# A change to a kernel

A Trainium2 kernel in raw Bass. Each change is traced through the code before it is run; then its result is given, and at the end why.

## The inputs

From the reference program:

~~~python
kernel_name = 'mk_gps_d1_gnn_r8_08c565'
~~~

The reference program's inputs, by name, type and shape:

~~~text
x: float32 [6250, 256]
src: int32 [100000]
dst: int32 [100000]
edge_attr_64: float32 [100000, 64]
node_vec1: float32 [6250, 1]
L0_gnn_W_self: float32 [256, 256]
L0_gnn_W_func: float32 [256, 256]
L0_gnn_W_att: float32 [1, 576]
L0_mix_Wq: float32 [256, 256]
L0_mix_bq: float32 [256]
L0_mix_Wk: float32 [256, 256]
L0_mix_bk: float32 [256]
L0_mix_Wv: float32 [256, 256]
L0_mix_bv: float32 [256]
L0_mix_Wo: float32 [256, 256]
L0_mix_bo: float32 [256]
L0_mix_W1: float32 [256, 1024]
L0_mix_b1: float32 [1024]
L0_mix_W2: float32 [1024, 256]
L0_mix_b2: float32 [256]
L0_mix_ln1_g: float32 [256]
L0_mix_ln1_b: float32 [256]
L0_mix_ln2_g: float32 [256]
L0_mix_ln2_b: float32 [256]
L0_ffn_router_w1: float32 [256, 128]
L0_ffn_router_b1: float32 [128]
L0_ffn_router_w2: float32 [128, 6]
L0_ffn_router_b2: float32 [6]
L0_ffn_expert_w1: float32 [6, 256, 256]
L0_ffn_expert_b1: float32 [6, 256]
L0_ffn_expert_w2: float32 [6, 256, 256]
L0_ffn_expert_b2: float32 [6, 256]
L0_ffn_expert_w3: float32 [6, 256, 256]
L0_ffn_expert_b3: float32 [6, 256]
~~~

## The kernel

This version passes the check below. Parts that the changes do not touch are left out, as marked.

~~~python
from contextlib import ExitStack
import concourse.bass as bass
from concourse import mybir
F32 = mybir.dt.float32
I32 = mybir.dt.int32
U32 = mybir.dt.uint32
BF16 = mybir.dt.bfloat16
F32R = mybir.dt.float32r
ALU = mybir.AluOpType
ACT = mybir.ActivationFunctionType
AX = mybir.AxisListType
N, D = 6250, 256
E, ED = 100000, 64
R = 125
GROUP = 2 * R
GROUPS = N // GROUP
BLOCKS = N // R
LISTS = E // R
KEYS = 8
STEPS = 850
QS, CS = 85, 10
JH = CS // 2
LROW = CS * R
RUN = 17
# ... lines 25 to 35 stand in the diff
EXPERTS = 6
PART = 3
ZS = STEPS // GROUPS
AHEAD = 10
STOCK = 8
APART = 1e3
# ... lines 42 to 49 left out
PRODUCTS = [("blocks", 0, 0), ("blocks", 0, 1)] + [(kind, g, j) for i in range(1, GROUPS + 1) for kind, g, j in
            [("func", i - 1, 0), ("func", i - 1, 1), ("kv", i - 1, 0), ("kv", i - 1, 1)]
            + ([("index", i - 8, 0)] if 8 <= i < 12 else [])] + [("spread", k, h) for k in range(PART) for h in range(2)]
SLOT = {p: n for n, p in enumerate(PRODUCTS)}
READ_BY = {"func": "scored", "kv": "p1_phi", "index": "a_done", "blocks": "spread"}
# ... lines 55 to 63 left out
T = 128
# ... lines 65 to 71 left out
TILES = tuple((2 * GROUP * n + EXPERTS * (T - 1)) // T for n in PARTS)
# ... lines 73 to 75 left out
PART_OF = [k for k, n in enumerate(PARTS) for _ in range(n)]
TPART = [k for k, n in enumerate(TILES) for _ in range(n)]
# ... lines 78 to 88 left out
def freed(eng, sem, count):
    if not (isinstance(count, int) and count <= 0):
        eng.wait_ge(sem, count)
def repeated(eng, n, body, first=0, peeled=1):
    for i in range(first, first + peeled):
        body(i)
    with eng.Fori(first + peeled, n) as i:
        body(i)
def build(nc, x, src, dst, attr, wselfT, wfuncT, wfunc, att_nodes, att_edge, wq, wk, wv, wo, w1, w2,
# ... lines 98 to 100 left out
    with ctx:
        def sb(name, shape, dt=F32, stack=ctx):
            return stack.enter_context(nc.sbuf_tensor(name, shape, dt))
        sems = {}
        def s(name):
            if name not in sems:
                sems[name] = ctx.enter_context(nc.semaphore(name))
            return sems[name]
        xn_rows = nc.dram_tensor("xn_rows", (N, D), F32).ap()
        xnT_d = nc.dram_tensor("xnT_d", (GROUPS, 128, 2 * GROUP), F32).ap()
# ... lines 111 to 120 left out
        sorted_d = [nc.dram_tensor(f"sorted_d{p}", (n * (GROUPS - 1) * 128, D), F32).ap() for p, n in enumerate(FILLS)]
        y_d = [nc.dram_tensor(f"y_d{p}", (T * n, D), F32).ap() for p, n in enumerate(TILES)]
# ... lines 123 to 125 left out
        ident = sb("ident", [128, 128])
# ... lines 127 to 141 left out
        b1_c = sb("b1_c", [128, FC])
# ... lines 143 to 178 left out
        before = sb("before", [TABLES, 1])
        gates = sb("gates", [RUNS, TABLES + 2 + 3, RUN])
# ... lines 181 to 194 left out
        xn_in, xnT_in = w(0, [R, 2, D]), w(1, [128, 2, GROUP])
        f_self = w(1, [R, 2, D])
        n_x = [w(4 + k, [R, 2, D]) for k in range(LN)]
        n_xT = [w(k, [128, 2, GROUP]) for k in (2, 3, 0, 1)]
# ... lines 199 to 208 left out
        m_q, m_e, m_r, m_n = w(2, [128, 2, GROUP]), w(3, [128, 2, GROUP]), w(4, [128, 2, GROUP]), w(5, [128, 2, GROUP])
        m_z, m_y, m_yb, m_yT = w(6, [R, 2, D]), w(7, [R, 2, D]), w(8, [R, 2, D]), w(9, [128, 2, GROUP])
        m_h = w(10, [128, FC, GROUP], 4)
        m_z2, m_o = w(14, [R, 2, D]), w(15, [R, 2, D])
        c_x1, c_xT = [w(8, [R, 2, D]), w(9, [R, 2, D])], [w(10, [128, 2, GROUP]), w(11, [128, 2, GROUP])]
        c_rh = [w(12, [128, 2 * GROUP])[:, k * GROUP:(k + 1) * GROUP] for k in range(2)]
# ... lines 215 to 262 left out
        wo_s = sb("wo_s", [128, 2, D], stack=place)
        w1_s = sb("w1_s", [128, 2, FF], stack=place)
        w2_s = sb("w2_s", [128, FC, D], stack=place)
        kvbd = sb("kvbd", [128, 2, 128], stack=place)
        ksbd = sb("ksbd", [128, 2, 128], stack=place)
# ... lines 268 to 289 left out
        bank = [ctx.enter_context(nc.psum_tensor(f"bank{i}", [128, 512], F32)) for i in range(8)]
        def pt(b):
            return bank[b][:, 0:2 * GROUP].rearrange("p (c n) -> p c n", c=2)
        def pr_(b):
            return bank[b][0:R, :].rearrange("p (j n) -> p j n", j=2)
        def ph(b):
            return bank[b][:, :].rearrange("p (c n) -> p c n", c=2)
# ... lines 297 to 304 left out
            b = blocks_of_part(p - 1)
            z, m = k - TILE0[p] - BACK, TILES[p] - BACK
            return [] if z < 0 else [b[a] for a in range(z * len(b) // m, (z + 1) * len(b) // m)]
        def last_blocks():
            return blocks_of_part(len(PARTS) - 1)
        assert all(TILES[p] - BACK >= 2 * PARTS[p - 1] for p in range(1, len(PARTS)))
# ... lines 311 to 320 stand in the diff
        def _(sp):
            def load(sem, dst_, src_):
                sp.dma_start(dst_, src_).then_inc(s(sem), 16)
            def load_rows(sem, dst_, src_):
                for a, b in ((0, SPLIT), (SPLIT, R)):
                    sp.dma_start(dst_[a:b], src_[a:b]).then_inc(s(sem), 16)
            with nc.allow_non_contiguous_dma(reason="one index of each pair of edge tiles"):
# ... lines 328 to 362 left out
            def mix_weights(k):
                if k < 6:
                    load("w2_in", rv[:, k, :], rowvecs[k:k + 1, :].to_broadcast([R, D]))
                else:
                    to, src_ = ((wq_s[:], cols(wq)), (wo_s[:], cols(wo)), (w1_s[:], cols(w1)), (w2_s[:], cols(w2)),
                                (bv_bc[:], bkv[:, D:2 * D].to_broadcast([128, D])), (bq_c[:], bq), (b1_c[:], b1),
# ... lines 369 to 402 left out
            def relative_in(k):
                freed(sp, s("k_pe"), scored(k - 1, "s2"))
# ... lines 405 to 419 left out
            sp.wait_ge(s("kv_done"), 1)
# ... lines 421 to 436 left out
            fill_v = [t.rearrange("(g a p) d -> g p a d", a=FILLS[p], p=128) for p, t in enumerate(sorted_d)]
# ... lines 438 to 445 left out
            for i in range(GROUPS):
# ... lines 447 to 455 left out
                if i < GROUPS - 1:
                    run_in(2 * i + 3)
                    relative_in(2 * i + 3)
                    for p, n in enumerate(FILLS):
# ... lines 460 to 466 left out
            sp.wait_ge(s("m_q"), GROUPS)
# ... lines 468 to 515 left out
        def _(pool):
# ... lines 517 to 527 left out
            pool.affine_select(out=ident[:], in_=ident[:], compare_op=ALU.not_equal, fill=1.0, base=0,
# ... lines 529 to 590 left out
        def _(pe):
            def mm(o, l, r, first, last_, **kw):
                return pe.matmul(o, l, r, start=first, stop=last_, **kw)
            pe.wait_ge(s("tab_v"), 1)
            pe.wait_ge(s("consts"), 4)
            for c in range(CS):
                for k in range(KEYS):
                    last = mm(bank[1][0:QS, c:c + 1], below[:, k, c::CS], ones_p[0:LISTS // KEYS, 0:1], k == 0, k == KEYS - 1)
            last.then_inc(s("tab_ps"), 1)
            pe.wait_ge(s("w_in"), 16 * LOADS_EARLY)
            for c in range(2):
                for o in range(2):
                    last = mm(bank[0][:, 2 * c:2 * c + 2], wfunc_s[:, o, c * 128:(c + 1) * 128],
# ... lines 604 to 609 left out
            def its_bank(kind, g, j):
                return bank[ROTATION[SLOT[kind, g, j] % len(ROTATION)]]
            def bank_read(kind, g, j):
                n = SLOT[kind, g, j] - len(ROTATION)
                if n >= 0:
                    was, g0, j0 = PRODUCTS[n]
                    pe.wait_ge(s(READ_BY[was]), g0 + 1 if was == "index" else 2 * g0 + j0 + 1)
            def transposes(g):
                pe.wait_ge(s("normed"), g + 1)
                freed(pe, s("columns"), g)
                for c in range(2):
                    for j in range(2):
                        last = pe.transpose(pt(2)[:, c, j * R:(j + 1) * R], n_x[g % LN][:, j, c * 128:(c + 1) * 128],
                                            ident[0:R, 0:R])
                last.then_inc(s("turned"), 1)
            def func(g, j):
                pe.wait_ge(s("columns"), g + 1)
                bank_read("func", g, j)
                for c in range(2):
                    last = mm(its_bank("func", g, j)[0:R, 0:D + 2], n_xT[g % XB][:, c, j * R:(j + 1) * R], wfuncT_s[:, c, :],
                              c == 0, c == 1)
                last.then_inc(s("func"), 1)
            def kv_part(g, j):
                bank_read("kv", g, j)
                to = its_bank("kv", g, j)
                for c in range(2):
                    mm(to[0:R, :], n_xT[g % XB][:, c, j * R:(j + 1) * R], wkv_s[:, c, :], c == 0, False,
                       skip_group_check=True)
                last = mm(to[0:R, 0:D], ones_p[0:PART, 0:R], bk_p[:, PART, :], False, True, skip_group_check=True)
                last.then_inc(s("p1_kv"), 1)
            def kv_sum(g, j):
                pe.wait_ge(s("p1_phi"), 2 * g + j + 1)
                pe.wait_ge(s("p1_v"), 2 * g + j + 1)
                for c in range(2):
                    last = mm(bank[7][:, c * 129:(c + 1) * 129], p_phi[g % PB][:, j, c * 128:(c + 1) * 128],
                              p_v[g % PB][j][:, c, :], False, False, skip_group_check=True)
                last.then_inc(s("p1_sum"), 1)
            def index_columns(a):
                pe.wait_ge(s("l_done"), a // 2 + 1)
                bank_read("index", a, 0)
                for j in range(JH):
                    k = JH * (a % 2) + j
                    last = pe.transpose(its_bank("index", a, 0)[0:R, j * QS:(j + 1) * QS], (src_f, rel_l)[a // 2][:, k * R:(k + 1) * R],
                                        ident[0:QS, 0:QS])
                last.then_inc(s("a_ps"), 1)
            pe.wait_ge(s("v_ones"), 2 * PB + FB + 3)
            mm(bank[7][:, 0:258], zeros[:, 0:128], zeros[:, 0:258], True, False, skip_group_check=True)
            for i in range(GROUPS + 3):
# ... lines 658 to 666 left out
                if i == GROUPS + 2:
                    pe.wait_ge(s("scored"), 2 * GROUPS)
                    pe.transpose(bank[2][0:BLOCKS, 0:R], sc[:], ident[0:R, 0:R]).then_inc(s("look_ps"), 1)
# ... lines 670 to 672 left out
                if i == 0:
                    pe.wait_ge(s("tab_v"), 5)
                    for c in range(CS):
                        last = pe.transpose(its_bank("blocks", 0, c // JH)[0:BLOCKS, c % JH * QS:(c % JH + 1) * QS], blocks_oh[:, c, :],
                                            ident[0:QS, 0:QS])
                    last.then_inc(s("tab_ps"), 1)
            mm(bank[7][:, 0:258], zeros[:, 0:128], zeros[:, 0:258], False, True,
               skip_group_check=True).then_inc(s("kv_done"), 1)
            pe.wait_ge(s("spread"), 2)
            pe.wait_ge(s("s2_parts"), PART)
            for k in range(PART):
                for h in range(2):
                    bank_read("spread", k, h)
                    last = mm(its_bank("spread", k, h)[0:R, 0:JH * QS], s2_b[:, k, 0:R], spread[:, h * JH * QS:(h + 1) * JH * QS],
# ... lines 687 to 690 left out
            def queries(g):
                pe.wait_ge(s("m_xnT"), 16 * (g + 1))
                freed(pe, s("l_self"), g)
                for o in range(2):
                    for c in range(2):
                        last = mm(pt(0)[:, o, :], wq_s[:, c, o * 128:(o + 1) * 128], xnT_in[:, c, :], c == 0, c == 1)
                last.then_inc(s("m_q"), 1)
            def self_part(g):
                pe.wait_ge(s("m_qread"), 2 * (g + 1))
                pe.wait_ge(s("m_min"), 2 * (g + 1))
                for j in range(2):
                    for c in range(2):
                        last = mm(pr_(0)[:, j, :], xnT_in[:, c, j * R:(j + 1) * R], wself_s[:, c, :], c == 0, c == 1)
# ... lines 704 to 715 stand in the diff
                for j in range(2):
                    for c in range(2):
                        last = mm(pr_(1)[:, j, :], m_e[:, c, j * R:(j + 1) * R], wo_s[:, c, :], c == 0, c == 1)
# ... lines 719 to 735 stand in the diff
                    pe.wait_ge(s("m_hread"), g * 8 + 8)
                if j == 0 and h == 0:
                    freed(pe, s("m_z2"), g)
                for f in range(h * FC // 2, (h + 1) * FC // 2):
                    last = mm(pr_(7)[:, j, :], m_h[:, f, j * R:(j + 1) * R], w2_s[:, f, :], f == 0, f == FC - 1)
                if h == 1:
                    last.then_inc(s("m_d"), 1)
            def look_up(k):
                pe.wait_ge(s("k_dve"), scored(k, "oh"))
                for z in range(RUN):
                    q, c = divmod(RUN * k + z, CS)
                    last = mm(k_look[:, PART * z:PART * (z + 1)], rel_oh[0:R, z * R:z * R + 128], s2_p[:, c * QS + q, :], True, True)
                last.then_inc(s("k_pe"), 1)
            def turn_scores(k):
                pe.wait_ge(s("k_dve"), scored(k, "u1"))
                pe.transpose(k_turn, k_u[:], ident[0:R, 0:R]).then_inc(s("k_pe"), 1)
            def ends(k):
                pe.wait_ge(s("k_dve"), scored(k, "sb"))
                mm(k_ends[:, 0:RUN], k_b[:, 0:1], ident[0:RUN, 0:RUN], True, True)
                mm(k_ends[:, RUN:2 * RUN], k_b[:, R - 1:R], ident[0:RUN, 0:RUN], True, True).then_inc(s("k_pe"), 1)
            def carried(k):
                pe.wait_ge(s("k_dve"), scored(k, "row"))
                mm(k_col, k_rows[0:1, 0, :], ones_row[:, 0:1], True, True)
                mm(k_moved, ones_row[:, 0:R], k_rows[0:1, 2, :], True, True).then_inc(s("k_pe"), 1)
            def turn_back(k):
# ... lines 761 to 779 stand in the diff
                freed(pe, s("summed"), n - 1)
                mm(bank[3 + n % 2][0:R, 0:D + 1], onehot[:, n % AHEAD, :], ring[:, n % RING, 0:D + 1], True, True).then_inc(s("stepped"), 1)
            def steps(i, z0, z1):
                for z in range(z0, z1):
                    step(i * ZS + z)
            def body(i, more=True):
                steps(i, 0, 1)
                if more:
                    queries(i + 1)
# ... lines 789 to 792 left out
                if more:
                    attention(i + 1)
# ... lines 795 to 804 left out
                steps(i, 18, 20)
                down(i, 1, 0)
                steps(i, 20, 22)
                down(i, 1, 1)
                steps(i, 22, 30)
                if more:
                    turn(i + 1)
                steps(i, 30, ZS)
            pe.wait_ge(s("w2_in"), 16 * LOADS_MIX)
            pe.wait_ge(s("kvbd"), 4)
            pe.wait_ge(s("wself"), 2)
            queries(0)
            attention(0)
            project(0)
            self_part(0)
            turn(0)
            for n in range(-LEAD, 0):
                scores(n)
            for i in range(GROUPS):
                body(i, i < GROUPS - 1)
            def residual(g):
                k = g % CBUF
# ... lines 827 to 829 left out
                mm(to, ident[0:R, 0:R], c_xn[k], True, False)
                pe.wait_ge(s("c_have"), 2 * g + 2)
                mm(to, ident[0:R, 0:R], c_self[k], False, True).then_inc(s("c_gnn"), 1)
            def norm_turn(g):
                pe.wait_ge(s("normed"), GROUPS + 2 * (g + 1))
                freed(pe, s("c_xT"), g)
                for c in range(2):
                    for j in range(2):
                        last = pe.transpose(pt(1)[:, c, j * R:(j + 1) * R],
                                            accv[:, 2 * g + j, c * 128:(c + 1) * 128], ident[0:R, 0:R])
                last.then_inc(s("c_T1"), 1)
            def router(g):
                pe.wait_ge(s("c_xT"), g + 1)
                freed(pe, s("c_lg"), g - 1)
                for c in range(2):
                    last = mm(bank[3 + 4 * (g % 2)][:, 0:GROUP], rw1_s[:, c, :], c_xT[g % 2][:, c, :], c == 0, c == 1)
                last.then_inc(s("c_rh_ps"), 1)
            def logits(g):
                pe.wait_ge(s("c_rh"), g + 1)
                for j in range(2):
                    last = mm(bank[3 + 4 * (g % 2)][0:R, 256 + 8 * j:256 + 8 * j + EXPERTS],
                              c_rh[g % 2][:, j * R:(j + 1) * R], rw2_s[:], True, True)
                last.then_inc(s("c_lg_ps"), 1)
            def ranks(p):
# ... lines 854 to 856 left out
                to = bank[RANKS_IN[p]]
                mm(to[0:R, 280:280 + n], tri, r_m[:, 0:n], True, False)
                mm(to[0:R, 280:280 + n], ones, r_cum[:, 0:n], False, True)
                mm(to[0:R, 272:272 + EXPERTS], ones, r_e[:, 0, :], True, True).then_inc(s("r_ps"), 1)
# ... lines 861 to 873 left out
            def choose(k):
                p = TPART[k]
                if p not in experts:
                    pe.wait_ge(s("slots"), p + 1)
                    _, experts[p] = nc.values_load_multi_w_load_instructions(
                        te_i[:, p * EPACK:(p + 1) * EPACK], engines=[mybir.EngineType.PE], min_val=0, max_val=(1 << 24) - 1,
                        skip_runtime_bounds_check_because="seven counts of five comparisons each, packed by route_slots")
                z = k - TILE0[p]
                return bass.ds(((experts[p][z % EPACK] >> (3 * (z // EPACK))) & 7).with_bounds(min_val=0, max_val=EXPERTS - 1), 1)
            def tile_turn(k):
                pe.wait_ge(s(f"third_in{k % 3}"), 16 * (2 * AIN[k % 3] + k // 3 + 1))
                freed(pe, s("g_xT"), k)
                for c in range(2):
                    for j in range(JT):
                        last = pe.transpose(ph(0)[:, c, j * 128:(j + 1) * 128], g_x[k % 3][:, j, c * 128:(c + 1) * 128],
                                            ident[:])
                last.then_inc(s("g_T"), 1)
            def layer1(k):
# ... lines 892 to 894 left out
                for o in range(2):
                    for c in range(2):
                        last = mm(ph(2 + k % 2)[:, o, 0:T], g_w1[k % 2][:, c, o * 128:(o + 1) * 128],
                                  g_xT[k % 2][:, c, 0:T], c == 0, c == 1)
                last.then_inc(s("g_h1"), 1)
            def layer2(k):
# ... lines 901 to 903 left out
                for o in range(2):
                    for c in range(2):
                        last = mm(ph(4 + k % 2)[:, o, 0:T], g_w2[k % 2][:, c, o * 128:(o + 1) * 128],
                                  g_h1[k % 2][:, c, 0:T], c == 0, c == 1)
                last.then_inc(s("g_h2"), 1)
            def layer3(k):
# ... lines 910 to 912 left out
                for j in range(JT):
                    for c in range(2):
                        last = mm(ph(6 + k % 2)[:, j, :], g_h2[k % 2][:, c, j * 128:(j + 1) * 128],
# ... lines 916 to 934 left out
        def _(act):
            def ln_rstd(g, var_ready, ln_done, rstd_done, v, l, r):
                act.wait_ge(s(var_ready), 2 * g + 2)
                act.activation(l[:], v[:, :, 1], ACT.Ln, bias=eps_c[:]).then_inc(s(ln_done), 1)
# ... lines 939 to 941 left out
            def n_rstd(g):
                m, l, r = (mv, lnv, rstd) if g % 2 == 0 else (mv2, lnv2, rstd2)
                act.wait_ge(s("var"), 2 * g + 2)
                act.activation(l[:], m[:, :, 1], ACT.Ln, bias=eps_c[:]).then_inc(s("ln"), 1)
# ... lines 946 to 948 left out
            def n_columns(g):
# ... lines 950 to 952 left out
                act.activation(n_xT[g % XB], pt(2), ACT.Copy).then_inc(s("columns"), 1)
            def func_copy(g, j):
# ... lines 955 to 957 left out
                of = bank[ROTATION[SLOT["func", g, j] % len(ROTATION)]]
                act.activation(f_s[g % FB][:, j, 0:D], of[0:R, 0:D], ACT.Copy).then_inc(s("f_done"), 1)
                act.activation(f_s[g % FB][:, j, D + 1:D + 2], of[0:R, D:D + 1], ACT.Copy).then_inc(s("f_done"), 1)
                act.activation(sc[:, 2 * g + j:2 * g + j + 1], of[0:R, D + 1:D + 2], ACT.Copy).then_inc(s("scored"), 1)
# ... lines 962 to 965 left out
            def kv_parts(g, j):
                act.wait_ge(s("p1_kv"), 2 * g + j + 1)
                kv = bank[ROTATION[SLOT["kv", g, j] % len(ROTATION)]][0:R, :]
# ... lines 969 to 971 left out
                act.activation(p_v[g % PB][j][:, :, 0:128], kv[:, D:2 * D].rearrange("p (c n) -> p c n", c=2),
                               ACT.Copy).then_inc(s("p1_v"), 1)
                act.wait_ge(s("p1_exp"), 4 * g + 2 * j + 1)
                act.activation(kv[:, 0:D], kv[:, 0:D], ACT.Relu).then_inc(s("p1_exp"), 1)
            act.wait_ge(s("v_ones"), 2 * PB + FB + 3)
            for i in range(GROUPS + 3):
# ... lines 978 to 987 left out
                if i == 1:
                    act.wait_ge(s("tab_ps"), 3)
                    for h in range(2):
                        act.activation(spread[:, h * JH * QS:(h + 1) * JH * QS],
                                       bank[ROTATION[SLOT["blocks", 0, h]]][0:BLOCKS, 0:JH * QS], ACT.Copy).then_inc(s("spread"), 1)
            act.wait_ge(s("look_ps"), 2)
            for k in range(PART):
                for h in range(2):
                    act.activation(s2_p[:, h * JH * QS:(h + 1) * JH * QS, k],
                                   bank[ROTATION[SLOT["spread", k, h] % len(ROTATION)]][0:R, 0:JH * QS],
                                   ACT.Copy).then_inc(s("s2_spread"), 1)
            def m_queries(g):
                act.wait_ge(s("m_min"), 2 * (g + 1))
                freed(act, s("m_o_ps"), g)
                act.activation(m_e, m_q, ACT.Exp).then_inc(s("m_exp"), 1)
                freed(act, s("m_phi"), g)
                for o in range(2):
                    act.activation(m_r[:, o], pt(0)[:, o], ACT.Relu, bias=bq_c[:, o:o + 1]).then_inc(s("m_qread"), 1)
            def m_norm(g):
                ln_rstd(GROUPS + g, "var", "ln", "rstd", mv, lnv, rstd)
# ... lines 1008 to 1018 stand in the diff
            def distances(n):
                freed(act, s("stepped"), n - AHEAD + 1)
                act.activation(onehot[:, n % AHEAD, :], iota_r[:], ACT.Abs, bias=a_rel_v[:, n:n + 1], scale=-1.0).then_inc(s("far"), 1)
            def shares(n):
                k, z = divmod(n, RUN)
                if z == 0:
                    act.wait_ge(s("k_dve"), scored(k, "ap"))
                act.wait_ge(s("far"), n + 1)
                one = onehot[:, n % AHEAD, :]
                act.activation(one, one, ACT.Exp, bias=a_p[:, k % 2, z:z + 1], scale=-APART).then_inc(s("onehot"), 1)
            def rescale(k):
                act.wait_ge(s("k_dve"), scored(k, "cm"))
# ... lines 1031 to 1039 stand in the diff
                    distances(n + STOCK + 1)
                if 0 <= n + STOCK < STEPS:
                    shares(n + STOCK)
            def selections(i, z0, z1):
                for z in range(z0, z1):
                    select(i * ZS + z)
# ... lines 1046 to 1064 left out
            def self_copy(i):
                act.wait_ge(s("l_self_ps"), i + 1)
                freed(act, s("self_out"), 32 * i)
                act.activation(l_self, pr_(0), ACT.Copy).then_inc(s("l_self"), 1)
# ... lines 1069 to 1071 left out
            def clear(a, b):
                return act.activation(acc[:, a:b], zeros[0:R, 0:1].to_broadcast([R, b - a]), ACT.Copy).then_inc(s("cleared"), 1)
            m_norm(0)
            act.wait_ge(s("kv_done"), 1)
# ... lines 1076 to 1082 left out
            for n in range(-LEAD, 0):
# ... lines 1084 to 1086 left out
            def have_self(g):
# ... lines 1088 to 1090 left out
                for j in range(2):
                    act.activation(c_self[k][:, j], c_self[k][:, j], ACT.Copy,
                                   scale=have[:, 2 * g + j:2 * g + j + 1]).then_inc(s("c_have"), 1)
            def row_rstd(g):
                act.wait_ge(s("var"), 4 * GROUPS + 2 * g + 2)
                act.activation(lnv_b[:, 2 * g:2 * g + 2], mv_b[:, 2 * g:2 * g + 2, 1], ACT.Ln, bias=eps_c[:]).then_inc(s("ln"), 1)
# ... lines 1097 to 1099 left out
            def norm_copy(g):
                act.wait_ge(s("c_T1"), g + 1)
                freed(act, s("c_rh_ps"), g - 1)
                act.activation(c_xT[g % 2], pt(1), ACT.Copy).then_inc(s("c_xT"), 1)
            def router_relu(g):
                act.wait_ge(s("c_rh_ps"), g + 1)
                freed(act, s("c_lg_ps"), g - 1)
                act.activation(c_rh[g % 2], bank[3 + 4 * (g % 2)][:, 0:GROUP], ACT.Relu,
                               bias=rb1_c[:]).then_inc(s("c_rh"), 1)
# ... lines 1109 to 1130 left out
            def turned(k):
                act.wait_ge(s("g_T"), k + 1)
                freed(act, s("g_h1"), k - 1)
                act.activation(g_xT[k % 2][:, :, 0:T], ph(0)[:, :, 0:T], ACT.Copy).then_inc(s("g_xT"), 1)
            def relu1(k):
# ... lines 1136 to 1138 left out
                for o in range(2):
                    ins = act.activation(g_h1[k % 2][:, o, 0:T], ph(2 + k % 2)[:, o, 0:T], ACT.Relu,
                                         bias=eb_c[:, 0, e, o:o + 1].rearrange("p a b -> p (a b)"))
                ins.then_inc(s("g_relu1"), 1)
            def relu2(k):
# ... lines 1144 to 1146 left out
                for o in range(2):
                    ins = act.activation(g_h2[k % 2][:, o, 0:T], ph(4 + k % 2)[:, o, 0:T], ACT.Relu,
                                         bias=eb_c[:, 1, e, o:o + 1].rearrange("p a b -> p (a b)"))
                ins.then_inc(s("g_relu2"), 1)
            chosen = {}
            def act_expert(k):
                p = TPART[k]
                if p not in chosen:
                    act.wait_ge(s("slots"), p + 1)
                    _, chosen[p] = nc.values_load_multi_w_load_instructions(
                        te_i[:, p * EPACK:(p + 1) * EPACK], engines=[mybir.EngineType.Activation], min_val=0, max_val=(1 << 24) - 1,
                        skip_runtime_bounds_check_because="seven counts of five comparisons each, packed by route_slots")
# ... lines 1159 to 1173 left out
        def _(v):
# ... lines 1175 to 1186 left out
            def p1_norm(g):
# ... lines 1188 to 1190 left out
                for j in range(2):
                    ins = v.tensor_scalar(n_x[g % LN][:, j], n_x[g % LN][:, j], m[:, j, 0:1], r[:, j:j + 1], ALU.subtract,
                                          ALU.mult)
# ... lines 1194 to 1196 left out
            t.did(v.tensor_scalar(keys[:, 0, :], dlast[:], -float((R - 1) // 2), 1.0 / R, ALU.add, ALU.mult))
# ... lines 1198 to 1210 left out
            t.did(v.tensor_scalar(tabs[:, 1, :], bank[1][0:QS, 0:CS], float(LISTS - 1), None, ALU.min))
# ... lines 1212 to 1221 left out
            v.tensor_copy(wfuncT_s[:, :, D:D + 2], bank[0][:, 0:4].rearrange("p (c k) -> p c k", c=2)).then_inc(s("tab_v"), 1)
# ... lines 1223 to 1243 left out
            def p1_edges(c):
                h = c % ATTRS
                v.wait_ge(s(f"third_in{h}"), 32 * (c // ATTRS + 1))
                v.tensor_tensor(attr_s[:, h], attr_s[:, h], awe[:, None, :].to_broadcast([R, CHUNK, ED]),
                                ALU.mult).then_inc(s("attr_mul"), 1)
# ... lines 1249 to 1251 left out
            def kv_phi(g):
                for j in range(2):
                    v.wait_ge(s("p1_exp"), 4 * g + 2 * j + 2)
                    freed(v, s("p1_sum"), 2 * (g - PB) + j + 1)
                    v.scalar_tensor_tensor(p_phi[g % PB][:, j], p_exp[:, j], 1.0, bank[ROTATION[SLOT["kv", g, j] % len(ROTATION)]][0:R, 0:D], ALU.min,
# ... lines 1257 to 1270 left out
            def index_columns(a):
# ... lines 1272 to 1274 left out
                v.tensor_copy(to[:, :, j0:j0 + JH].rearrange("p q j -> p j q"),
                              bank[ROTATION[SLOT["index", a, 0] % len(ROTATION)]][0:R, 0:JH * QS].rearrange("p (j q) -> p j q", q=QS)).then_inc(s("a_done"), 1)
            def segment_starts():
# ... lines 1278 to 1280 left out
                t.did(v.tensor_scalar(reset[:, 1:LROW], reset[:, 1:LROW], -BIG, None, ALU.mult))
# ... lines 1282 to 1289 left out
            def carry_gates():
                v.wait_ge(s("pre_in"), 32)
                first, end, lst, rel, end0, lst0 = (gates[:, k, :] for k in range(TABLES + 2))
                run_on, carry, where = (gates[:, TABLES + 2 + k, :] for k in range(3))
                t.did(v.tensor_tensor(carry, first, end0, ALU.is_equal))
                t.did(v.tensor_tensor(run_on, lst, lst0, ALU.not_equal))
                t.settle()
                t.did(v.tensor_tensor(carry, carry, run_on, ALU.mult))
                t.did(v.tensor_tensor(first, first, end, ALU.is_equal))
                t.settle()
                t.did(v.tensor_tensor(first, first, carry, ALU.mult))
                t.did(v.scalar_tensor_tensor(where, rel, 1.0, carry, ALU.add, ALU.mult))
                t.settle()
                v.tensor_scalar(where, where, -1.0, None, ALU.add).then_inc(s("gates"), 1)
                v.tensor_scalar(carry, carry, BIG, -BIG, ALU.mult, ALU.add).then_inc(s("gates"), 1)
                v.tensor_scalar(run_on, first, BIG, -BIG, ALU.mult, ALU.add).then_inc(s("gates"), 1)
            def pack_blocks():
# ... lines 1307 to 1312 left out
                t.did(v.scalar_tensor_tensor(to, each[:, :, PACK:2 * PACK], 64.0, each[:, :, 0:PACK], ALU.mult, ALU.add))
                t.settle()
                t.did(v.scalar_tensor_tensor(to, each[:, :, 2 * PACK:3 * PACK], 4096.0, to, ALU.mult, ALU.add))
                t.settle()
                n = ZS - 3 * PACK
                t.did(v.scalar_tensor_tensor(to[:, :, 0:n], each[:, :, 3 * PACK:ZS], 262144.0, to[:, :, 0:n], ALU.mult, ALU.add))
# ... lines 1319 to 1363 left out
            t.did(v.tensor_copy(s2_c[:, 0, :], bank[2][0:BLOCKS, 0:R]))
# ... lines 1365 to 1368 left out
            v.wait_ge(s("kv_done"), 1)
            v.wait_ge(s("w2_in"), 16 * LOADS_MIX)
            v.wait_ge(s("consts"), CONSTS)
            for c in range(2):
                t.did(v.scalar_tensor_tensor(kvbd[:, c, :], bv_bc[:, c * 128:(c + 1) * 128],
                                             bank[7][:, c * 129 + 128:c * 129 + 129],
                                             bank[7][:, c * 129:c * 129 + 128], ALU.mult, ALU.add))
            t.settle()
            for c in range(2):
                v.tensor_tensor(kvbd[:, c, :], kvbd[:, c, :], bmask[:], ALU.mult).then_inc(s("kvbd"), 1)
                v.tensor_scalar(ksbd[:, c, :], bmask[:], bank[7][:, c * 129 + 128:c * 129 + 129], None,
                                ALU.mult).then_inc(s("kvbd"), 1)
            v.wait_ge(s("w2_in"), 16 * LOADS_MIX)
            for c in range(2):
                v.tensor_tensor(wself_s[:, c, c * 128:(c + 1) * 128], wself_s[:, c, c * 128:(c + 1) * 128], ident[:],
                                ALU.subtract).then_inc(s("wself"), 1)
            def blocks_of(i):
                _, values = nc.values_load_multi_w_load_instructions(
                    blk_pk[:, bass.ds(i * PACK, PACK)], engines=[mybir.EngineType.DVE], min_val=0, max_val=(1 << 24) - 1,
                    skip_runtime_bounds_check_because="four numbers below 64 each, packed by pack_blocks")
# ... lines 1389 to 1396 left out
            def scaled(own, z, mv_, rstd_, j):
                own.did(v.tensor_scalar(z[:, j], z[:, j], mv_[:, j, 0:1], rstd_[:, j:j + 1], ALU.subtract, ALU.mult))
            def by_row(z, to, k, op):
                return v.tensor_tensor(to, z, rv[:, k:k + 1, :].to_broadcast([R, 2, D]), op)
            def m_clip(g):
                v.wait_ge(s("m_q"), g + 1)
                freed(v, s("m_exp"), g)
                for o in range(2):
                    v.tensor_scalar(m_q[:, o], pt(0)[:, o], bq_c[:, o:o + 1], 0.0, ALU.add,
                                    ALU.min).then_inc(s("m_min"), 1)
            def m_sum(g):
# ... lines 1408 to 1410 left out
                v.tensor_tensor(m_n, m_e, m_r, ALU.add).then_inc(s("m_phi"), 1)
            def m_den(g):
                own = Own(v, s("ma_own"), 3, g)
                v.wait_ge(s("m_nd"), g + 1)
                own.did(v.tensor_scalar(m_q, pt(1), 1e-6, None, ALU.add))
                return own
            def m_inverse(own, o):
                if o == 0:
                    own.settle()
                own.did(v.reciprocal(m_q[:, o], m_q[:, o]))
            def m_quotient(own, g):
# ... lines 1422 to 1428 stand in the diff
                m_inverse(own, 1)
                m_quotient(own, g)
            def m_biased(g):
                v.wait_ge(s("m_xn"), 32 * (g + 1))
                freed(v, s("m_T"), g)
                by_row(xn_in, m_z, 0, ALU.add).then_inc(s("m_xb"), 1)
            def m_residual(g):
                v.wait_ge(s("m_xb"), g + 1)
                v.wait_ge(s("m_o_ps"), g + 1)
                v.tensor_tensor(m_z, pr_(1), m_z, ALU.add).then_inc(s("m_z"), 1)
            def m_spread(g, own, j):
                v.wait_ge(s("m_z"), g + 1)
                spread_of(own, m_z, st, j)
            def m_scaled(g, own, j):
                v.wait_ge(s("rstd"), GROUPS + g + 1)
                scaled(own, m_z, mv, rstd, j)
            def m_gained(own):
                own.settle()
                own.did(by_row(m_z, m_z, 1, ALU.mult))
            def m_normed(own):
                own.settle()
                own.end()
                by_row(m_z, m_y, 2, ALU.add).then_inc(s("m_y"), 1)
# ... lines 1452 to 1460 left out
            def m_keep(g):
                v.wait_ge(s("m_y"), g + 1)
                freed(v, s("m_z2"), g)
                by_row(m_y, m_yb, 3, ALU.add).then_inc(s("m_yb"), 1)
# ... lines 1465 to 1475 left out
            def m_gained2(own):
                own.settle()
                own.did(by_row(m_z2, m_z2, 4, ALU.mult))
# ... lines 1479 to 1485 left out
            def m_last(g, own):
                v.wait_ge(s("m_affine"), g + 1)
                own.settle()
                own.end()
                v.tensor_tensor(m_o, m_o, m_x, ALU.add).then_inc(s("m_out"), 1)
            def second_half(g):
                own = Own(v, s("mc_own"), 6, g)
                own.k = 2
                return own
            m_clip(0)
            m_sum(0)
            m_attention(0)
            m_biased(0)
            m_residual(0)
            m_affine(0)
            m_keep(0)
            v.memset(zrow, 0.0).then_inc(s("zrow"), 1)
            def one_hot(k):
                v.wait_ge(s("rel_in"), 16 * (k + 1))
                v.tensor_scalar(rel_oh[:], rel_oh[:], iota_p[:], None, ALU.is_equal).then_inc(s("k_dve"), 1)
            def of_target(k):
                v.wait_ge(s("k_pe"), scored(k, "s2"))
                v.tensor_reduce(k_u[:], k_look[0:R].rearrange("p (z k) -> p z k", k=PART), AX.X, ALU.add).then_inc(s("k_dve"), 1)
            def of_source(k):
                v.wait_ge(s("k_dve"), scored(k, "u0"))
                v.wait_ge(s(f"rows_in{k % 3}"), 16 * RUN * (k // 3 + 1))
                v.tensor_tensor(k_u[:], k_u[:], ring[:, RUN * (k % 3):RUN * (k % 3 + 1), D + 1], ALU.add).then_inc(s("k_dve"), 1)
            def of_edge(k):
                v.wait_ge(s("k_pe"), scored(k, "ut"))
                v.wait_ge(s(f"run_in{k % 2}"), 64 * (k // 2 + 1))
                v.tensor_tensor(k_e[:], k_turn, rowt[:, k % 2, 1, 0:R], ALU.add).then_inc(s("k_dve"), 1)
            def leaky(k):
                v.wait_ge(s("k_dve"), scored(k, "t"))
                v.scalar_tensor_tensor(k_e[:], k_e[:], 0.01, k_e[:], ALU.mult, ALU.max).then_inc(s("k_dve"), 1)
            def forward(k):
                v.wait_ge(s("k_dve"), scored(k, "le"))
                v.tensor_tensor_scan(k_f[:], rowt[:, k % 2, 0, 0:R], k_e[:], -BIG, ALU.add, ALU.max).then_inc(s("k_dve"), 1)
            def backward(k):
                v.wait_ge(s("k_dve"), scored(k, "sf"))
                v.tensor_tensor_scan(k_b[:, ::-1], rowt[:, k % 2, 0, R:0:-1], k_f[:, ::-1], -BIG, ALU.add, ALU.max).then_inc(s("k_dve"), 1)
            def running(k):
                v.wait_ge(s("k_pe"), scored(k, "fl"))
                here, was = k_m[:, k % 2, :], k_m[:, (k + 1) % 2, :]
                if k:
                    v.tensor_copy(here[:, 0:1], was[:, RUN:RUN + 1]).then_inc(s("k_dve"), 1)
                else:
                    v.memset(here[:, 0:1], -BIG).then_inc(s("k_dve"), 1)
                v.tensor_tensor_scan(here[:, 1:], ctab[:, k % 2, 0, :], k_ends[:, RUN:2 * RUN], was[:, RUN:RUN + 1] if k else -BIG,
                                     ALU.add, ALU.max).then_inc(s("k_dve"), 1)
            def carries(k):
                v.wait_ge(s("k_dve"), scored(k, "run"))
                was = k_m[:, k % 2, 0:RUN]
                v.tensor_tensor(k_rows[:, 0, :], was, ctab[:, k % 2, 1, :], ALU.add).then_inc(s("k_dve"), 1)
                v.tensor_tensor(k_rows[:, 1, :], k_ends[:, 0:RUN], was, ALU.max).then_inc(s("k_dve"), 1)
                v.wait_ge(s("k_dve"), scored(k, "max"))
                v.tensor_tensor(k_rows[:, 2, :], k_rows[:, 1, :], was, ALU.subtract).then_inc(s("k_dve"), 1)
            def moved(k):
                v.wait_ge(s("k_pe"), scored(k, "col"))
                v.tensor_copy(k_mi[:], k_col).then_inc(s("k_dve"), 1)
                freed(v, s("k_corr"), k)
                v.scalar_tensor_tensor(k_cm[:], frel[:, k % 2, :], iota_p[0:R], k_moved, ALU.is_equal, ALU.mult).then_inc(s("k_dve"), 1)
            def whole_max(k):
                v.wait_ge(s("k_dve"), scored(k, "mi"))
                v.tensor_tensor_scan(k_f[:], rowt[:, k % 2, 0, 0:R], k_b[:], k_mi[:], ALU.add, ALU.max).then_inc(s("k_dve"), 1)
            def below_max(k):
                v.wait_ge(s("k_dve"), scored(k, "f2"))
                v.tensor_tensor(k_e[:], k_e[:], k_f[:], ALU.subtract).then_inc(s("k_dve"), 1)
            def kept(k):
                v.wait_ge(s("k_pe"), scored(k, "pt"))
# ... lines 1555 to 1587 stand in the diff
                    k, y = divmod(n, RUN)
                    scores(n)
                    if y == 0:
                        v.wait_ge(s("k_corr"), k + 1)
                    v.wait_ge(s("stepped"), n + 1)
                    freed(v, s("summed"), n)
                    to = accv[:, bass.ds(at[z], 1), :].rearrange("p b n -> p (b n)")
                    v.scalar_tensor_tensor(to, to, corr[:, k % 2, y:y + 1], bank[3 + n % 2][0:R, 0:D + 1], ALU.mult,
# ... lines 1596 to 1677 left out
            for n in range(-LEAD, 0):
# ... lines 1679 to 1699 left out
            def rows(g):
# ... lines 1701 to 1704 left out
                for j in range(2):
                    v.scalar_tensor_tensor(c_x1[k][:, j], accv[:, 2 * g + j, 0:D], rden[:, 2 * g + j:2 * g + j + 1],
                                           pr_(2 + 2 * k)[:, j], ALU.mult, ALU.add).then_inc(s("c_r"), 1)
# ... lines 1708 to 1717 left out
            def norm(g):
                k = g % 2
                v.wait_ge(s("rstd"), 2 * GROUPS + g + 1)
                for j in range(2):
                    b = 2 * g + j
                    v.tensor_scalar(accv[:, b, 0:D], c_x1[k][:, j], mv_b[:, b, 0:1], rstd_b[:, b:b + 1], ALU.subtract,
                                    ALU.mult).then_inc(s("normed"), 1)
            def keep_logits(g):
# ... lines 1726 to 1728 left out
                v.tensor_tensor(lg_b[:, 2 * g:2 * g + 2, :],
                                bank[3 + 4 * (g % 2)][0:R, 256:272].rearrange("p (j n) -> p j n", j=2)[:, :, 0:EXPERTS],
# ... lines 1731 to 1739 left out
            def row(p, k):
# ... lines 1741 to 1743 left out
            def route_scores(p):
                v.wait_ge(s("c_lg"), GROUP0[p] + PARTS[p])
                o.did(v.tensor_reduce(row(p, 0), blocks_in(p, lg_b), AX.X, ALU.max))
                o.settle()
                v.tensor_tensor(wide(p, r_pr), blocks_in(p, lg_b), along(p, 0), ALU.subtract).then_inc(s("r_dve"), 1)
            def route_shares(p):
                pr = wide(p, r_pr)
                v.wait_ge(s("r_act"), 2 * p + 1)
                o.did(v.tensor_reduce(row(p, 1), pr, AX.X, ALU.add))
                o.settle()
                o.did(v.reciprocal(row(p, 1), row(p, 1)))
                o.settle()
                o.did(v.tensor_tensor(pr, pr, along(p, 1), ALU.mult))
                o.settle()
            def route_best(p, k):
                oh, pr = wide(p, r_oh[k]), wide(p, r_pr)
                o.did(v.tensor_reduce(row(p, k), pr, AX.X, ALU.max))
                o.settle()
                o.did(v.tensor_tensor(oh, pr, along(p, k), ALU.is_equal))
# ... lines 1763 to 1772 left out
                else:
                    v.tensor_tensor(row(p, 3), row(p, 1), row(p, 0), ALU.subtract).then_inc(s("r_dve"), 1)
# ... lines 1775 to 1912 left out
def lay_out(i):
# ... lines 1914 to 1916 left out
    col = lambda b: c(b.reshape(-1, 128).T)
# ... lines 1918 to 1942 left out
~~~

## The check

Each version is built for the chip and then run in the instruction-level simulator with its race detector on. The run must end, and the outputs must be finite and agree with the reference within bounds. A version can fail by a data race, a semaphore race, a deadlock, NaN or inf, wrong values, a read of memory that it has not written, or a refusal by the build. The simulator fills memory that was never written with NaN and refuses most reads of bytes that still belong to an earlier tile. The race detector takes semaphore waits and drains, with what follows from them, as order. Queue order serves between TensorE's matmuls and transposes, except in the row-tile case below; on another engine it does not order a compute instruction's write after an earlier compute instruction's read, whatever the distance. It also counts as data races, when nothing orders them, two engines on one PSUM bank and 32-partition quadrant, reads included; two matmuls from different row tiles of one tiling mode into one bank and quadrant; and two Pool instructions in which different Q7 cores both read or both write the same 16 partitions, the cores being counted from each operand's start partition. A wait on an engine's compute instruction covers its earlier compute instructions. Most reads of SBUF or PSUM bytes last written under another tensor's name are refused, padding included.

## Change 1, to the kernel above

~~~diff
--- before.py
+++ after.py
@@ -25,11 +25,15 @@
 RUNS = STEPS // RUN
 RING = 3 * RUN
 ROW = D + 2
-LEAD = 24
+LEAD = 31
 RIN = [(RUNS + 2 - k) // 3 for k in range(3)] + [0]
 TABLES = 4
-BY_DVE = ("oh", "u0", "u1", "t", "le", "sf", "sb", "start", "run", "min", "max", "row", "mi", "cm", "f2", "p", "ap")
-BY_PE = ("s2", "ut", "fl", "col", "pt")
+BY_DVE = dict(oh=0, u0=3, u1=3, t=6, le=6, sf=7, sb=8, start=11, run=11, min=12, max=12, row=12, mi=15, cm=15, f2=16, p=17, ap=20)
+BY_PE = dict(s2=2, ut=5, fl=10, col=14, pt=19)
+CORR = 18
+ORDER = {by: {w: n + 1 for n, w in enumerate(sorted(((k, what) for k in range(RUNS) for what in at),
+                                                    key=lambda w: (RUN * w[0] + at[w[1]], w[0], list(at).index(w[1]))))}
+         for by, at in (("dve", BY_DVE), ("pe", BY_PE))}
 FF = 1024
 FC = FF // 128
 HEAD = 32
@@ -311,10 +315,10 @@
         block = ctx.enter_context(nc.Block())
         LOADS_EARLY, LOADS_MIX, LOADS_LATE, CONSTS = 7, 20, 3 * EXPERTS, 14
         def scored(k, what):
-            return k * (17 if what in BY_DVE else 5) + (BY_DVE.index(what) if what in BY_DVE else BY_PE.index(what)) + 1
-        def stage_of(n):
-            return divmod(n + LEAD, RUN)
-        chain = bank[6]
+            return ORDER["dve" if what in BY_DVE else "pe"][k, what] if k >= 0 else 0
+        def runs_at(n):
+            return [(k, n + LEAD - RUN * k) for k in range(max(0, (n + LEAD) // RUN - 1), min(RUNS, (n + LEAD) // RUN + 1))]
+        chain = bank[2]
         k_look, k_far, k_moved = chain[:, 0:PART * RUN], chain[0:R, 64:64 + RUN], chain[0:R, 96:96 + RUN]
         k_turn, k_ends, k_col = chain[0:RUN, 128:128 + R], chain[0:1, 256:256 + 2 * RUN], chain[0:RUN, 300:301]
         @block.sync
@@ -704,12 +708,9 @@
                 last.then_inc(s("l_self_ps"), 1)
             def attention(g):
                 pe.wait_ge(s("m_phi"), g + 1)
-                freed(pe, s("m_z"), g)
                 freed(pe, s("m_yT"), g)
                 for o in range(2):
-                    mm(pt(1)[:, o, :], ksbd[:, o, :], m_n[:, o, :], True, True)
-                for o in range(2):
-                    last = mm(pt(2)[:, o, :], kvbd[:, o, :], m_n[:, o, :], True, True)
+                    last = mm(pt(1)[:, o, :], ksbd[:, o, :], m_n[:, o, :], True, True)
                 last.then_inc(s("m_nd"), 1)
             def project(g):
                 pe.wait_ge(s("m_att"), g + 1)
@@ -719,17 +720,16 @@
                 last.then_inc(s("m_o_ps"), 1)
             def turn(g):
                 pe.wait_ge(s("m_y"), g + 1)
-                freed(pe, s("m_yT"), g)
                 for c in range(2):
                     for j in range(2):
-                        last = pe.transpose(pt(2)[:, c, j * R:(j + 1) * R], m_y[:, j, c * 128:(c + 1) * 128],
+                        last = pe.transpose(pt(1)[:, c, j * R:(j + 1) * R], m_y[:, j, c * 128:(c + 1) * 128],
                                             ident[0:R, 0:R])
                 last.then_inc(s("m_T"), 1)
             def hidden(g, f):
                 pe.wait_ge(s("m_yT"), g + 1)
-                freed(pe, s("m_hread"), g * 8 + f)
+                freed(pe, s("m_hread"), g * 8 + f - 1)
                 for c in range(2):
-                    last = mm(bank[5][:, 0:GROUP], w1_s[:, c, f * 128:(f + 1) * 128], m_yT[:, c, :], c == 0, c == 1)
+                    last = mm(bank[5 + f % 2][:, 0:GROUP], w1_s[:, c, f * 128:(f + 1) * 128], m_yT[:, c, :], c == 0, c == 1)
                 last.then_inc(s("m_h"), 1)
             def down(g, j, h):
                 if h == 0:
@@ -761,19 +761,10 @@
                 pe.wait_ge(s("k_dve"), scored(k, "p"))
                 pe.transpose(k_far, k_e[:], ident[0:RUN, 0:RUN]).then_inc(s("k_pe"), 1)
             def scores(n):
-                k, at = stage_of(n)
-                if k >= RUNS:
-                    return
-                if at == 1:
-                    look_up(k)
-                if at == 3:
-                    turn_scores(k)
-                if at == 7:
-                    ends(k)
-                if at == 10:
-                    carried(k)
-                if at == 14:
-                    turn_back(k)
+                for k, at in runs_at(n):
+                    for what, do in (("s2", look_up), ("ut", turn_scores), ("fl", ends), ("col", carried), ("pt", turn_back)):
+                        if at == BY_PE[what]:
+                            do(k)
             def step(n):
                 scores(n)
                 pe.wait_ge(s("onehot"), n + 1)
@@ -1008,11 +999,11 @@
             def m_turn(g):
                 act.wait_ge(s("m_T"), g + 1)
                 freed(act, s("m_h"), g * 8)
-                act.activation(m_yT, pt(2), ACT.Copy).then_inc(s("m_yT"), 1)
+                act.activation(m_yT, pt(1), ACT.Copy).then_inc(s("m_yT"), 1)
             def m_hidden(g, f):
                 act.wait_ge(s("m_h"), g * 8 + f + 1)
                 freed(act, s("m_d"), 2 * g)
-                act.activation(m_h[:, f], bank[5][:, 0:GROUP], ACT.Relu, bias=b1_c[:, f:f + 1]).then_inc(s("m_hread"), 1)
+                act.activation(m_h[:, f], bank[5 + f % 2][:, 0:GROUP], ACT.Relu, bias=b1_c[:, f:f + 1]).then_inc(s("m_hread"), 1)
             def m_norm2(g):
                 ln_rstd(g, "m_var2", "m_ln2", "m_rstd2", mv2, lnv2, rstd2)
             a_rel_v = a_rel[:].rearrange("p q c -> p (q c)")
@@ -1031,9 +1022,9 @@
                 freed(act, s("summed"), RUN * (k - 1))
                 act.activation(corr[:, k % 2, :], k_cm[:], ACT.Exp, scale=-1.0).then_inc(s("k_corr"), 1)
             def select(n):
-                k, at = stage_of(n)
-                if k < RUNS and at == 12:
-                    rescale(k)
+                for k, at in runs_at(n):
+                    if at == CORR:
+                        rescale(k)
                 if n == -STOCK:
                     distances(0)
                 if 0 <= n + STOCK and n + STOCK + 1 < STEPS:
@@ -1422,7 +1413,7 @@
                 own.settle()
                 own.end()
                 freed(v, s("m_o_ps"), g)
-                v.tensor_tensor(m_e, pt(2), m_q, ALU.mult).then_inc(s("m_att"), 1)
+                v.tensor_tensor(m_e, m_n, m_q, ALU.mult).then_inc(s("m_att"), 1)
             def m_attention(g):
                 own = m_den(g)
                 m_inverse(own, 0)
@@ -1555,33 +1546,31 @@
                 freed(v, s("onehot"), RUN * (k - 1))
                 v.tensor_scalar(a_p[:, k % 2, :], k_far, LEAST, None, ALU.max).then_inc(s("k_dve"), 1)
             def scores(n):
-                k, at = stage_of(n)
-                if k >= RUNS:
-                    return
-                if at == 0:
-                    one_hot(k)
-                if at == 2:
-                    of_target(k)
-                    of_source(k)
-                if at == 4:
-                    of_edge(k)
-                    leaky(k)
-                if at == 5:
-                    forward(k)
-                if at == 6:
-                    backward(k)
-                if at == 8:
-                    running(k)
-                if at == 9:
-                    carries(k)
-                if at == 11:
-                    moved(k)
-                if at == 12:
-                    whole_max(k)
-                if at == 13:
-                    below_max(k)
-                if at == 15:
-                    kept(k)
+                for k, at in runs_at(n):
+                    if at == BY_DVE["oh"]:
+                        one_hot(k)
+                    if at == BY_DVE["u0"]:
+                        of_target(k)
+                        of_source(k)
+                    if at == BY_DVE["t"]:
+                        of_edge(k)
+                        leaky(k)
+                    if at == BY_DVE["sf"]:
+                        forward(k)
+                    if at == BY_DVE["sb"]:
+                        backward(k)
+                    if at == BY_DVE["run"]:
+                        running(k)
+                    if at == BY_DVE["row"]:
+                        carries(k)
+                    if at == BY_DVE["mi"]:
+                        moved(k)
+                    if at == BY_DVE["f2"]:
+                        whole_max(k)
+                    if at == BY_DVE["p"]:
+                        below_max(k)
+                    if at == BY_DVE["ap"]:
+                        kept(k)
             def steps(i, at, z0, z1):
                 for z in range(z0, z1):
                     n = i * ZS + z
~~~

### Trace

1. Inventory of the hunks, in order.
 - Constants: LEAD 24→31. BY_DVE and BY_PE become stage maps, CORR=18 is new, and ORDER numbers the increments of `k_dve` and `k_pe`.
 - `scored` reads ORDER, `runs_at` replaces `stage_of`, and `chain` moves from bank 6 to bank 2.
 - `attention`: the wait on `m_z` goes, and so does the kvbd product into `pt(2)`.
 - `turn`: target is bank 1, and the wait on `m_yT` goes.
 - `hidden`: alternates banks 5 and 6, with the wait on `m_hread` lowered by one.
 - PE `scores`: table driven over one or two runs.
 - ACT `m_turn` reads `pt(1)`, `m_hidden` reads bank 5+f%2, and `select` uses CORR.
 - DVE `m_quotient` multiplies `m_n` rather than `pt(2)`.
 - DVE `scores`: two runs may be active.

2. Counter numbering. RUNS=50. Run 0 takes DVE positions 0..20 and run 1 takes 17..37. Sorted, the first fifteen increments run from `oh`(0) to `f2`(0).
 - The count by name is oh, u0, u1, t, le, sf, sb, start, run, min, max, row, mi, cm, f2, so f2=15 and p(0)=16. Position 17 ties p(0) with oh(1), and the smaller k goes first, so oh(1)=17 and then ap(0)=18.
 - PE: s2(0)=1, ut(0)=2, fl(0)=3, col(0)=4. Position 19 ties pt(0) with s2(1), giving pt(0)=5 and s2(1)=6.

3. Does the emission order match? At n=-14, `runs_at` gives (0,17),(1,0). DVE emits `below_max(0)` and then `one_hot(1)`, which is 16 and then 17. At n=-12 it gives (0,19),(1,2), and PE emits `turn_back(0)` and then `look_up(1)`, which is 5 and then 6. The last run, 49, reaches stage 20 at n=833+20-31=822, inside 850. A middle n=100 gives k=6 at 29 (no stage) and k=7 at 12, which is right. The numbering holds.

4. Bank 1 in the mix: is each earlier read closed? `attention(g)` waits on `m_yT` ≥ g, the ACT read of `pt(1)` by `m_turn(g-1)`. That follows `m_T`, `m_y` and so `m_z`, so the dropped `m_z` wait is implied. `project(g)` waits on `m_att`, after `m_den` has read bank 1. `turn(g)` waits on `m_y` g+1, after `m_residual`. Every owner is released.

5. `hidden(g, f)` writes bank 5+f%2, last used by f-2. Product number 8g+f-2 is read once `m_hread` ≥ 8g+f-1, the very value waited on. For g=0, f=0 the value is -1 and is skipped. For g=1, f=0 it waits on 7, the read of f=6 in bank 5. Eight is even, so parity continues across groups. Bank 6 was last read by early work that lies before `m_turn(0)` on ACT, whose `m_yT` PE awaits. The double buffering is sound as far as it is printed.

6. `m_n` is now read by DVE and rewritten by `m_sum(g+1)` on DVE, and queue order is not enough. `m_queries(g+1)` waits on `m_o_ps` ≥ g+1 before its Exp, and that follows `project(g)` and `m_att`. The first waits of `m_sum` are left out, but it adds `m_e`, so a wait on `m_exp` is its natural input. No fault is shown here.

7. What does `m_quotient` now compute? Before, it was (kvbdᵀ·phi)/den, followed by `wo_s` in `project`. Now it is phi/den, followed by the same `wo_s`. Folding kvbd into the output weights could be algebraically valid, since den is constant inside a head. The diff, however, adds no product of kvbd with `wo_s`, and `kvbd` is still built by `v.tensor_tensor(kvbd[...], ..., bmask)` with no printed mixing reader left. `project` still uses `wo_s[:, c, :]`. The attention numerator is lost, so the values are wrong. Its size against the bounds cannot be formed from the page, because the term is an average over 6250 nodes and may be small.

8. Single buffers under overlap. `k_e` of run k is last read by `turn_back(k)` at 19, and run k+1 writes it in `of_edge` at its stage 6 (23). `k_u` is written by k+1 at stage 3 (20), after run k's `turn_scores` at 5. `rel_oh` is rewritten at 17, after `look_up(k)` at 2, and the load waits on `k_pe` s2. `k_f` and `k_b` are last used at 16 and 17. These hold in data.

9. Bank 2, in the steady state. PE stage 19 of run k holds `turn_back(k)` and `look_up(k+1)`, and `kept(k)` on DVE reads `k_far` at stage 20. The Trainium skill's PSUM page says two engines on one bank and quadrant collide even at disjoint columns. Is the look-up finished before `kept` reads? For n ≥ 1, DVE's previous step did `v.wait_ge(s("stepped"), n)`, and PE's step n-1 comes after its `scores(n-1)` and so after `look_up(k+1)`. That wait orders them: run 1's `kept` stands at n=6 and its neighbour's look-up at n=5.

10. Bank 2, in the lead. Run 0 reaches stage 19 at n=-12 and stage 20 at n=-11. The PE loop is `for n in range(-LEAD, 0): scores(n)`, with no step, hence no `stepped`.
 - PE: `turn_back(0)` waits on `k_dve` 16 and increments `k_pe` to 5. Then `look_up(1)` waits on `k_dve` 17, which `one_hot(1)` gave, and issues 17 matmuls into `k_look` on all 128 partitions of bank 2. Only the last raises `k_pe` to 6.
 - DVE: `kept(0)` waits on `k_pe` ≥ scored(0,"pt") = 5, its `freed(v, s("onehot"), -17)` is skipped, and it reads `k_far` in partitions 0..124 of bank 2.
 - Does `look_up(1)` wait for `kept(0)`? It would need 18 and waits on 17. Does `kept(0)` wait for `look_up(1)`? It would need 6 and waits on 5. `of_target(1)`, which does wait on 6, comes after `kept(0)` in DVE's order. Neither direction is closed.

11. Was this closed before? With LEAD 24 and no overlap, `look_up(1)` waited on `oh`(1)=18, issued after `kept(0)`=17, so the wait covered the read. The overlap removed it. The DVE lead body at 1679 and after is left out; as printed, nothing there is known to wait on `k_pe` 6.

12. Other reads of bank 2. `moved(k)` at 15 precedes `one_hot(k+1)` at 17, which `look_up(k+1)` waits on. The first use, `look_up(0)`, waits on `oh`(0), issued after DVE's `s2_c` copy of bank 2. The later phase reuses bank 2 after steps that depend on `a_p` and so on `kept`. These close.

13. Weighing. Two faults stand. The lead-in leaves PE writes of `look_up(1)` and the DVE read of `kept(0)` unordered on one PSUM bank and its quadrants, and the race detector should meet this first, before any output is compared. The missing kvbd factor would give wrong values afterwards, if it exceeds the bounds. The forecast is a data race, with wrong values as the runner-up.

Verdict before the run: it fails with a data race (chance of passing: 6 in 100).

### Result

The version failed with a data race.

~~~text
PsumBankConflict: PSUM bank conflict (core 0): PE WRITE(bank2) and the earlier DVE READ(bank2) both use PSUM bank 2, partitions 0-31, and nothing orders them: the earlier instruction is DVE instruction #399 and engine PE is only synchronized with DVE instructions through #398.
Prior Instruction I-29157 : DVE TensorScalarPtr wait:S[k_pe]>=5 out=[dt.float32@a_p_set:[[34, 125], [1, 17]]] in=[dt.float32@bank2_set+64:[[512, 125], [1, 17]], -30000] op0=AluOpType.max reverse0=False op1=AluOpType.bypass reverse1=False apply_transpose=False is_tensor_scalar_addr=False is_scalar_tensor_tensor=False is_tensor_tensor_scan=False negate_second_output=False  update:S[k_dve]++1
Current Instruction I-7135 :  PE Matmult wait:S[k_dve]>=17 out=[dt.float32@bank2_set:[[512, 128], [1, 3]]] in=[dt.bfloat16@s2_p_set+1788:[[2550, 125], [1, 3]], dt.bfloat16@rel_oh_set:[[2128, 125], [1, 128]]] start_tensor_calc=True stop_tensor_calc=True tile_size=(128, 128) tile_position=(0, 0) 
~~~

## Trying a fix

Step 10 found this race: bank 2's read #399 is `kept(0)`, waiting on `k_pe` ≥ 5; the write is `look_up(1)`, waiting on `k_dve` ≥ 17. `kept` must await the neighbour's `s2`. Step 7's lost `kvbd` factor is restored by folding it into `wo_s`, leaving bank 2 to the chain.

~~~diff
--- before.py
+++ after.py
@@ -805,4 +805,12 @@
             pe.wait_ge(s("kvbd"), 4)
             pe.wait_ge(s("wself"), 2)
+            for c in range(2):
+                last = pe.transpose(bank[7][:, c * 128:(c + 1) * 128], kvbd[:, c, :], ident[:])
+            last.then_inc(s("kv_done"), 1)
+            pe.wait_ge(s("wself"), 3)
+            for c in range(2):
+                last = mm(ph(7)[:, c, :], kvbd[:, c, :], wo_s[:, c, :], True, True)
+            last.then_inc(s("kv_done"), 1)
+            pe.wait_ge(s("wself"), 4)
             queries(0)
             attention(0)
@@ -1374,4 +1382,8 @@
                 v.tensor_tensor(wself_s[:, c, c * 128:(c + 1) * 128], wself_s[:, c, c * 128:(c + 1) * 128], ident[:],
                                 ALU.subtract).then_inc(s("wself"), 1)
+            v.wait_ge(s("kv_done"), 2)
+            v.tensor_copy(kvbd[:], bank[7][:, 0:2 * 128].rearrange("p (c n) -> p c n", c=2)).then_inc(s("wself"), 1)
+            v.wait_ge(s("kv_done"), 3)
+            v.tensor_copy(wo_s[:], ph(7)).then_inc(s("wself"), 1)
             def blocks_of(i):
                 _, values = nc.values_load_multi_w_load_instructions(
@@ -1543,5 +1555,5 @@
                 v.tensor_tensor(k_e[:], k_e[:], k_f[:], ALU.subtract).then_inc(s("k_dve"), 1)
             def kept(k):
-                v.wait_ge(s("k_pe"), scored(k, "pt"))
+                v.wait_ge(s("k_pe"), scored(k + 1, "s2") if k + 1 < RUNS else scored(k, "pt"))
                 freed(v, s("onehot"), RUN * (k - 1))
                 v.tensor_scalar(a_p[:, k % 2, :], k_far, LEAST, None, ALU.max).then_inc(s("k_dve"), 1)
~~~

`kept(0)` now awaits `k_pe` 6, and `look_up(1)` needs only `oh`, issued earlier, so no cycle arises. The fold uses bank 7 after its `kvbd` reads, and every handover is waited on. It reuses `kv_done` and `wself`, whose new increments follow the counted ones on the same engines. It is exact in algebra because the denominator is constant inside a head. Left-out waits of `m_sum` or the loads remain a risk. Chance of passing: 75 in 100.

The patched version passed the check.

The pass confirms that the race is closed and the fold harmless; the patched version was not run on a chip. It cures both faults and keeps the change. "`kept` must await the neighbour's `s2`" is too strong: `look_up(1)` could instead wait for `ap`(0)=18, as far as the printed lines show. That would serve in the lead-in only: in the main loop DVE reaches `kept(k)` only after a wait on `stepped` that PE meets after `look_up(k+1)`, so the same wait there would deadlock. PE now holds `queries(0)` until the fold ends. That `kv_done` and `wself` had no further uses rested on left-out lines. No run tested the fold alone.

## Why change 1 failed

The deciding rule, one bank and 32-partition quadrant for one engine at a time whatever the columns, stands in the check and in the Trainium skill's PSUM page. Before the change the look-up waited on `oh`(1), issued after `kept(0)`. That page says the hardware does not arbitrate and colliding reads mostly return wrong data, so a chip would be harmed whenever the two overlap (not run).

The trace in hindsight. The forecast was right, by the real cause, which step 10 decided.

One slip, in step 8: "`k_f` and `k_b` are last used at 16 and 17" swaps them. `whole_max` reads `k_b` at 16; `below_max` reads `k_f` at 17. Nothing turned on it.

Step 6 guessed at the left-out waits of `m_sum`; step 5 rested on unseen early use of bank 6.

Step 7's missing factor is real in the algebra, but no run shows whether its loss would break the bounds: the failing version stopped at the race, and the patched version already has the factor back.

To carry over. When pipelined runs are made to overlap, recount what each semaphore value covers where two stages tie, and check each pair sharing a PSUM bank and quadrant, especially in a lead-in that lacks the main loop's waits.
